# A change to a kernel

A Trainium2 kernel in raw Bass. Each change is traced through the code before it is run; then its result is given, and at the end why.

## The inputs

From the reference program:

~~~python
kernel_name = 'mk_xattn_ffn_d2_seqx_r4_b0ce83'
~~~

The reference program's inputs, by name, type and shape:

~~~text
x: float32 [16, 128, 256]
ctx_768: float32 [16, 128, 192]
L0_xattn_ln1_g: float32 [256]
L0_xattn_ln1_b: float32 [256]
L0_xattn_ln2_g: float32 [192]
L0_xattn_ln2_b: float32 [192]
L0_xattn_Wq: float32 [256, 256]
L0_xattn_bq: float32 [256]
L0_xattn_Wk: float32 [192, 256]
L0_xattn_bk: float32 [256]
L0_xattn_Wv: float32 [192, 256]
L0_xattn_bv: float32 [256]
L0_xattn_Wo: float32 [256, 256]
L0_xattn_bo: float32 [256]
L0_ffn_slot_init: float32 [64, 256]
L0_ffn_slot_scale: float32 [64, 1]
L0_ffn_w1: float32 [128, 512]
L0_ffn_b1: float32 [128]
L0_ffn_w2: float32 [64, 128]
L0_ffn_b2: float32 [64]
L0_ffn_gru_wih: float32 [768, 256]
L0_ffn_gru_whh: float32 [768, 256]
L0_ffn_gru_bih: float32 [768]
L0_ffn_gru_bhh: float32 [768]
L0_ffn_wv: float32 [256, 256]
L0_ffn_bv: float32 [256]
L0_ffn_wo: float32 [256, 256]
L0_ffn_bo: float32 [256]
L0_ffn_tau: float32 [1]
L1_xattn_Wq: float32 [256, 256]
L1_xattn_bq: float32 [256]
L1_xattn_Wk: float32 [192, 256]
L1_xattn_bk: float32 [256]
L1_xattn_Wv: float32 [192, 256]
L1_xattn_bv: float32 [256]
L1_xattn_W1: float32 [256, 512]
L1_xattn_b1: float32 [512]
L1_xattn_W2: float32 [512, 256]
L1_xattn_b2: float32 [256]
L1_ffn_gate_w: float32 [8, 256]
L1_ffn_w13_weight: float32 [8, 1024, 256]
L1_ffn_w2_weight: float32 [8, 256, 512]
~~~

## The kernel

This version passes the check below. Parts that the changes do not touch are left out, as marked.

~~~python
from contextlib import ExitStack
import numpy as np
import concourse.bass as bass
from concourse import mybir
F32 = mybir.dt.float32
ALU = mybir.AluOpType
ACT = mybir.ActivationFunctionType
AXX = mybir.AxisListType.X
P = 128
B, S, D = 16, 128, 256
DC = 192
KD = D // P
GB = 4
GT = GB * S
NG = B // GB
NSLOT, TOPK = 64, 8
NH, HD = 16, 16
HT8 = P // HD
HT4 = HT8 // 2
H1 = 2 * D
NE, INTER = 8, 512
NGRP, NPICK = 4, 2
ROW = D + NE
NT = B * S * NPICK // P + NE - 1
EPS = 1e-5
NEG = -3.0e38
def columns(parts):
    at, out = 0, {}
    for name, n in parts:
        out[name] = (at, n)
# ... lines 31 to 37 stand in the diff
    ("aW1", KD * H1), ("aW2", H1 // P * D), ("gate", KD * NE),
    ("upper", P), ("col_no", P), ("before_group", NGRP * NGRP), ("before_expert", NE * NE), ("tile_start", B), ("tile_no", NT), ("tile_first", NT), ("expert_no", NE),
])
KEEP_A = KEEP["w1"][0]
# ... lines 42 to 49 left out
def build(nc, x_d, ctx_d, ctxT_d, keep_d, fold_d, rows_d, experts_d, xh_d, out_d):
    with ExitStack() as stack:
        def sb(name, shape, dt=F32):
            return stack.enter_context(nc.sbuf_tensor(name, shape, dt))
        def sem(name):
            return stack.enter_context(nc.semaphore(name))
        ps = stack.enter_context(nc.psum_tensor("ps", [P, 8, 512], F32))
# ... lines 57 to 66 left out
        ring = sb("ring", [P, 6 * 1024])
        def kept(name, t=1):
            at, n = KEEP[name]
            v = keep[:, at:at + n]
            return v.rearrange("p (t n) -> p t n", t=t) if t > 1 else v
        def fold(name, t=KD):
            at, n = FOLD[name]
            return ring[:, at:at + n].rearrange("p (t n) -> p t n", t=t)
# ... lines 75 to 78 left out
        ident, ones = kept("ident"), kept("ones")
# ... lines 80 to 99 left out
        V1 = sb("V1", [P, GB, 2, D])
        spare_hf = sb("HF", [P, H1 // P * GT])
        spare_ot = sb("OT", [P, KD * GT])
        def split(v, t):
            return v.rearrange("p (t n) -> p t n", t=t)
        HF, OT, xT0 = split(spare_hf[:, :], H1 // P), split(spare_ot[:, :], KD), split(XT0, KD)
        xT1 = sb("xT1", [P, KD, GT])
        C = split(a[:, 0:GB * DC], GB)
        CH, CT, Q, V = split(b, GB), split(c, KD), split(d, KD), split(e, GB)
        PR, PT = split(f[:, 0:512], GB), split(f[:, 512:1024], GB)
        HT = f[:, 0:512]
        LG, LK, EX, MK = (split(a[:, 256 * n:256 * n + 256], GB) for n in range(4))
        AL, RW = split(b[:, 0:256], GB), b[:, 256:512]
        AT = b[:, 512:1024].rearrange("p (h o n) -> p h o n", h=2, o=2)
        GI, NN = split(c[:, 0:512], KD), split(c[:, 512:1024], KD)
# ... lines 115 to 122 stand in the diff
        mv = {m: sb(f"mv_{m}", [P, GB, 2]) for m in norms}
        var = {m: sb(f"var_{m}", [P, GB]) for m in norms}
        minus_half = sb("minus_half", [P, GB])
        mark = sb("mark", [P, 1])
        nm = sb("nm", [P, GB])
# ... lines 128 to 134 stand in the diff
        hot = ring[:, 0:PICKS * P // 2].bitcast(BF16).rearrange("p (k n) -> p k n", k=PICKS)
        hot_tile = ring[:, PICKS * P // 2:PICKS * P // 2 + PICKS * NT].bitcast(BF16).rearrange("p (k v t) -> p k v t", k=PICKS, v=2)
        cmp1, cmp2 = (V1[:, 2 * h:2 * h + 2, :, :].rearrange("p t o n -> p (t o n)") for h in range(2))
        spare = ([XH3[:, n // 2, n % 2 * P:(n % 2 + 1) * P] for n in range(2 * GB)]
                 + [ring[:, 4864 + P * n:4864 + P * (n + 1)] for n in range(2 * GB)])
        prob, masked, first, second, picked, sums, sums2, total, place, work = (v.rearrange("p (b e) -> p b e", b=B) for v in spare[:10])
        one_hot = ring[:, 4096:4096 + PICKS * NT // 2].bitcast(BF16).rearrange("p (k t) -> p k t", k=PICKS)
# ... lines 142 to 166 left out
        keep_in, fold_in, rows_in = sem("keep_in"), sem("fold_in"), sem("rows_in")
        keep_in2, fold_in2 = sem("keep_in2"), sem("fold_in2")
        x_in, c_in, y_in, stored = (sem(t) for t in ("x_in", "c_in", "y_in", "stored"))
# ... lines 170 to 176 stand in the diff
        v1_zero, half_set = sem("v1_zero"), sem("half_set")
        blank_set, hot_ok, placed = sem("blank_set"), sem("hot_ok"), sem("placed")
        early_in, late_in = ([sem(f"expert_in{n}") for n in range(h * NE // 2, (h + 1) * NE // 2)] for h in range(2))
# ... lines 180 to 186 left out
        out_g, xh_g = (t.rearrange("(g b) p d -> g p b d", b=GB)
                       for t in (v[0:B * S, 0:D].rearrange("(b p) d -> b p d", b=B) for v in (out_d, xh_d)))
        LAST, UNITS = NG - 1, 2 * GB
        AHEAD = 4
        XT_PS, Y_PS = ps[:, 4, 0:D], [ps[:, 5 + u, 0:D] for u in range(2)]
        def tiles_of(eng, step):
            with eng.Fori(0, (NT - 3) // 2) as m:
                step(2 * m + 1, 1, m)
                step(2 * m + 2, 0, m + 1)
        def bank(k):
            return ps[:, k, :]
        def attend_bank(u):
            return 7 if u < UNITS - 1 else 0
        def halves(k, n=2):
            return ps[:, k:k + n, :].rearrange("p t (h n) -> p (t h) n", h=2)
        block = stack.enter_context(nc.Block())
        @block.sync
        def _(sp):
# ... lines 205 to 216 left out
            sp.dma_start(ring[:, 0:FOLD_A], fold_d[:, 0:FOLD_A]).then_inc(fold_in, 16)
            sp.dma_start(ring[:, FOLD_A:FOLD_N], fold_d[:, FOLD_A:FOLD_N]).then_inc(fold_in2, 16)
# ... lines 219 to 223 left out
            with sp.Fori(0, LAST) as n:
# ... lines 225 to 227 left out
            for n in range(NE // 2):
                if n == NE // 2 - 2:
                    sp.wait_ge(s["q1_ps"], NG)
                if n == NE // 2 - 1:
                    sp.wait_ge(s["sc_ps"], UNITS * NG)
                sp.dma_start(experts[:, (NE // 2 + n) * EXP_N:(NE // 2 + n + 1) * EXP_N], experts_d[NE // 2 + n]).then_inc(late_in[n], 16)
            sp.wait_ge(weights_ok, 2)
            sp.dma_start(xh_d[0:B * S, D:ROW].rearrange("(b p) e -> p b e", b=B), prob).then_inc(weights_in, 16)
            sp.wait_ge(added, 16 * NT)
        @block.gpsimd
        def _(pool):
            def root(n, name):
                pool.wait_ge(s["var_" + name], n + 1)
                pool.tensor_tensor(var[name][:, :], var[name][:, :], minus_half[:, :], ALU.pow).then_inc(s["rs_" + name], 1)
            def roots_in(m):
                root(m, "xh")
                pool.memset(CH[:, :, DC:D], 0.0).then_inc(s["ch_pad"], 1)
                root(m, "ch")
            def spread_keys(n, u):
                bb, t = u // 2, u % 2
                if u == 0:
                    pool.wait_ge(s["k"], n + 1)
                if u >= 2:
# ... lines 251 to 256 stand in the diff
            def add_bias(n):
                pool.wait_ge(s["xh3"], n + 1)
                pool.tensor_tensor(X1[:, :, :], X1[:, :, :],
                                   row("ab2").unsqueeze(1).broadcast_to([P, GB, D]), ALU.add).then_inc(s["xb"], 1)
# ... lines 261 to 264 left out
            pool.memset(V1[:, :, :, :], 0.0).then_inc(v1_zero, 1)
# ... lines 266 to 268 left out
            root(0, "xh2")
            root(0, "xh3")
            with pool.Fori(0, LAST) as n:
                spread_keys(n, 0)
                roots_in(n + 1)
# ... lines 274 to 290 stand in the diff
                if not isinstance(t, int) or t >= 2:
                    pool.wait_ge(picked_ok, t - 1)
                    pool.wait_ge(xt_ps, t - 1)
# ... lines 294 to 317 left out
        def _(act):
# ... lines 319 to 321 left out
            def context_turned(m):
                act.wait_ge(s["cT_ps"], m + 1)
                act.copy(CT[:, 0, :], bank(2))
                act.copy(CT[:, 1, :], bank(7)).then_inc(s["cT"], 1)
            def query(m):
                act.wait_ge(s["q_ps"], m + 1)
                for t in range(KD):
                    ins = act.activation(Q[:, t, :], bank(1 + t), ACT.Identity, bias=q_col[:, t:t + 1], scale=kept("ln2_g")[:, t:t + 1])
                ins.then_inc(s["q"], 1)
            def value(m):
                act.wait_ge(s["v_ps"], m + 1)
                act.copy(V, halves(0)).then_inc(s["v"], 1)
            def exp_scores(m):
                act.wait_ge(s["nm"], m + 1)
                for t in range(GB):
                    ins = act.activation(PR[:, t, :], bank(2)[:, t * S:(t + 1) * S], ACT.Exp, bias=nm[:, t:t + 1],
                                         scale=float(D) ** -0.5, accum_out=sm[:, t:t + 1])
                ins.then_inc(s["p"], 1)
            def probs_turned(m):
                act.wait_ge(s["pT_ps"], m + 1)
                act.copy(PT, split(bank(2), GB)).then_inc(s["pT"], 1)
            def rows2_turned(m):
                act.wait_ge(s["xT2_ps"], m + 1)
                act.copy(xT0[:, 0, :], bank(2))
                act.copy(xT0[:, 1, :], bank(0)).then_inc(s["xT2"], 1)
            def hidden(m):
                act.wait_ge(s["h_ps"], m + 1)
                act.activation(HT, bank(1), ACT.Gelu, bias=b1_col[:, 0:1], scale=1.0).then_inc(s["h"], 1)
            def exp_logits(m):
                act.wait_ge(s["top"], m + 1)
                for t in range(GB):
                    ins = act.activation(EX[:, t, :], LG[:, t, :], ACT.Exp, bias=nm[:, t:t + 1], scale=inv_tau[:, 0:1])
                ins.then_inc(s["ex"], 1)
            def shares_turned(m):
                act.wait_ge(s["aT_ps"], m + 1)
                for o in range(2):
                    ins = act.activation(AT[:, :, o, :], bank(0)[:, 0:2 * P].rearrange("p (h n) -> p h n", h=2),
                                         ACT.Copy, scale=kept("half_mask")[:, o:o + 1])
# ... lines 360 to 363 left out
            def candidate(m):
                act.wait_ge(s["n_pre"], m + 1)
                for t in range(KD):
                    ins = act.activation(NN[:, t, :], NN[:, t, :], ACT.Tanh, bias=kept("bih")[:, 4 + t:5 + t], scale=1.0)
                ins.then_inc(s["n_act"], 1)
            def key(n):
                act.wait_ge(s["k_ps"], n + 1)
                for k in range(KD):
                    ins = act.activation(KT[:, k, :], bank(5 + k), ACT.Identity, bias=kept("abk")[:, k:k + 1], scale=1.0)
# ... lines 373 to 376 left out
            def value1(n):
                act.wait_ge(s["v1_ps"], n + 1)
                for o in range(2):
                    half = lambda v: v.rearrange("p t (h n) -> p t h n", n=32)[:, :, :, o * HD:(o + 1) * HD]
                    ins = act.copy(half(V1[:, :, o, :]), half(halves(5)))
                ins.then_inc(s["v1"], 1)
            def query1(n):
                act.wait_ge(s["q1_ps"], n + 1)
                for t in range(KD):
                    ins = act.activation(Q1[:, t, :], bank(3 + t), ACT.Identity, bias=kept("abq")[:, t:t + 1], scale=1.0)
# ... lines 387 to 393 stand in the diff
                    act.wait_ge(s["ot_ps"], UNITS * n + u - 1)
                act.copy(PQ[u % 2], ps[:, 5:7, :].rearrange("p t (h n) -> p (t h) n", h=4)).then_inc(s["pt"], 1)
            def hidden1(n):
                for m in range(H1 // P):
                    act.wait_ge(s["f_ps"], H1 // P * n + m + 1)
                    ins = act.activation(HF[:, m, :], bank(3 + m), ACT.Relu, bias=ab1_col[:, m:m + 1], scale=1.0)
# ... lines 400 to 403 left out
            def gate_logits(n):
                act.wait_ge(s["gl_ps"], n + 1)
                act.copy(gl[:, bass.ds(n * GB, GB), :], split(bank(7)[:, 0:GB * NE], GB)).then_inc(s["gl"], 1)
            def exp_gate(lo, hi):
                act.wait_ge(g_diff, 1 if hi < B else 2)
                act.activation(prob[:, lo:hi], prob[:, lo:hi], ACT.Exp).then_inc(g_exp, 1)
# ... lines 410 to 417 left out
            act.dma_start(out_d[B * S:B * S + P, :], blank[:, 0:D]).then_inc(stored, 16)
            act.dma_start(xh_d[B * S:B * S + P, :], blank[:, :]).then_inc(stored, 16)
# ... lines 420 to 423 left out
            value(0)
            probs_turned(0)
# ... lines 426 to 428 left out
            hidden(0)
            exp_logits(0)
# ... lines 431 to 434 left out
            with act.Fori(0, LAST) as n:
                query1(n)
                rows_turned(n + 1)
                value1(n)
# ... lines 439 to 461 stand in the diff
                gates(n + 1)
                candidate(n + 1)
                key(n + 1)
                rows4_turned(n)
                rows3_turned(n + 1)
                gate_logits(n)
                store(n)
            query1(LAST)
# ... lines 470 to 476 stand in the diff
            gate_logits(LAST)
            store(LAST)
            act.sem_inc(turns, 1)
# ... lines 480 to 491 left out
            def step(t, u, half):
# ... lines 493 to 505 left out
        def _(pe):
            def mm(out, pairs):
                for k, (w, m) in enumerate(pairs):
                    ins = pe.matmul(out, w, m, start=(k == 0), stop=(k == len(pairs) - 1))
                return ins
            def turn(out, t):
                return pe.transpose(out, t, ident)
            def turn_rows(src, banks):
                for k, o in enumerate(banks):
                    for t in range(GB):
                        ins = turn(bank(o)[:, t * S:(t + 1) * S], src[:, t, k * P:(k + 1) * P])
# ... lines 517 to 525 left out
            def query(m):
                pe.wait_ge(s["xT"], m + 1)
                pe.wait_ge(s["cT"], m + 1)
                for h in range(KD):
                    ins = mm(bank(1 + h), [(qk[:, k, h * P:(h + 1) * P], xT0[:, k, :]) for k in range(KD)])
                ins.then_inc(s["q_ps"], 1)
            def value(m):
                pe.wait_ge(s["q"], m + 1)
                for t in range(GB):
                    ins = mm(halves(0)[:, t, :], [(CT[:, k, t * S:(t + 1) * S], vo[:, k, :]) for k in range(KD)])
                ins.then_inc(s["v_ps"], 1)
# ... lines 537 to 542 left out
            def turn_probs(m):
                pe.wait_ge(s["p"], m + 1)
                for t in range(GB):
                    ins = turn(bank(2)[:, t * S:(t + 1) * S], PR[:, t, :])
                ins.then_inc(s["pT_ps"], 1)
# ... lines 548 to 554 left out
            def turn_x2(m):
                pe.wait_ge(s["xh2"], m + 1)
                turn_rows(XH0, (2, 0)).then_inc(s["xT2_ps"], 1)
            def hidden(m):
                pe.wait_ge(s["xT2"], m + 1)
                mm(bank(1), [(w1[:, k, :], xT0[:, k, :]) for k in range(KD)]).then_inc(s["h_ps"], 1)
# ... lines 561 to 565 left out
            def slot_inputs(m):
                pe.wait_ge(s["al"], m + 1)
                mm(bank(2)[:, 0:GB * NSLOT], [(ones, AL.rearrange("p t n -> p (t n)"))]).then_inc(s["ws_ps"], 1)
                for h in range(2):
                    ins = turn(bank(0)[:, h * P:(h + 1) * P], AL[:, 2 * h:2 * h + 2, :].rearrange("p t n -> p (t n)"))
                ins.then_inc(s["aT_ps"], 1)
                for k in range(KD):
                    for t in range(GB):
                        at = (k * GB + t) * NSLOT
                        ins = mm(bank(1)[:, at:at + NSLOT], [(XH0[:, t, k * P:(k + 1) * P], AL[:, t, :])])
                ins.then_inc(s["si_ps"], 1)
            def gates(m):
                pe.wait_ge(s["aT"], m + 1)
                pe.wait_ge(s["gi"], m + 1)
                for g, o in enumerate((0, 2, 1)):
                    for h in range(KD):
                        at = (g * KD + h) * P
                        ins = mm(bank(o)[:, h * 256:(h + 1) * 256], [(kept("wih", KD)[:, k, at:at + P], GI[:, k, :]) for k in range(KD)])
                    ins.then_inc(s["gx_ps"], 1)
            def slot_values(m):
                pe.wait_ge(s["sn"], m + 1)
                for h in range(2):
                    ins = mm(bank(0)[:, h * D:(h + 1) * D], [(SN[:, k, h * P:(h + 1) * P], fvo[:, k, :]) for k in range(KD)])
                ins.then_inc(s["sv_ps"], 1)
            def slot_outputs(m):
                pe.wait_ge(s["sv"], m + 1)
                for t in range(GB):
                    ins = mm(halves(1)[:, t, :], [(AT[:, t // 2, t % 2, :], SV[:, t // 2, :])])
                    if t % 2:
                        ins.then_inc(s["fo_ps"], 1)
            def key(n):
                pe.wait_ge(y_in, 16 * (n + 1))
                for h in range(KD):
                    ins = mm(bank(5 + h), [(kept("aWk", KD)[:, k, h * P:(h + 1) * P], YT[:, k, :]) for k in range(KD)])
# ... lines 600 to 603 left out
            def value1(n):
                pe.wait_ge(s["k"], n + 1)
                for t in range(GB):
                    ins = mm(halves(5)[:, t, :], [(YT[:, k, t * S:(t + 1) * S], kept("aWv", KD)[:, k, :]) for k in range(KD)])
                ins.then_inc(s["v1_ps"], 1)
            def query1(n):
                pe.wait_ge(s["xT3"], n + 1)
                for h in range(KD):
                    ins = mm(bank(3 + h), [(kept("aWq", KD)[:, k, h * P:(h + 1) * P], xT0[:, k, :]) for k in range(KD)])
                ins.then_inc(s["q1_ps"], 1)
            def score1(n, u, at=3, ahead=1):
                bb, t = u // 2, u % 2
                pe.wait_ge(s["kb"], UNITS * n + u + 1)
                if u >= ahead:
                    pe.wait_ge(s["sub"], UNITS * n + u + 1 - ahead)
                elif not u:
                    pe.wait_ge(s["q1"], n + 1)
                for h in range(2):
                    own = slice(P // 2 * h, P // 2 * (h + 1))
# ... lines 623 to 645 stand in the diff
                    pe.wait_ge(s["ot"], UNITS * (n + 1) - (0 if own.stop == GT else 2))
                    for m in range(H1 // P):
                        ins = mm(bank(3 + m)[:, own], [(kept("aW1", KD)[:, k, m * P:(m + 1) * P], OT[:, k, own]) for k in range(KD)])
                        if own.stop == GT:
                            ins.then_inc(s["f_ps"], 1)
            def outputs1(n, half):
                if not half:
                    pe.wait_ge(s["f"], n + 1)
                for t in (2 * half, 2 * half + 1):
                    ins = mm(halves(3)[:, t, :], [(HF[:, k, t * S:(t + 1) * S], kept("aW2", H1 // P)[:, k, :]) for k in range(H1 // P)])
# ... lines 656 to 659 left out
            def gate_logits(n):
                pe.wait_ge(s["xT4"], n + 1)
                for t in range(GB):
                    ins = mm(bank(7)[:, t * NE:(t + 1) * NE], [(xT1[:, k, t * S:(t + 1) * S], kept("gate", KD)[:, k, :]) for k in range(KD)])
# ... lines 664 to 669 left out
            for m in range(KD):
                mm(ps[:, 3, m * D:(m + 1) * D], [(WqT[:, k, m * P:(m + 1) * P], WkT[:, k, :]) for k in range(KD)])
                ins = mm(ps[:, 5, m:m + 1], [(Wq[:, k, m * P:(m + 1) * P], kept("ln1_b")[:, k:k + 1]) for k in range(KD)])
# ... lines 673 to 676 left out
            for m in range(KD):
                ins = mm(ps[:, 7, m:m + 1], [(WkT[:, k, m * P:(m + 1) * P], u_col[:, k:k + 1]) for k in range(KD)])
# ... lines 679 to 681 left out
            for m in range(KD):
                mm(ps[:, 4, m * D:(m + 1) * D], [(WvT[:, k, m * P:(m + 1) * P], Wo[:, k, :]) for k in range(KD)])
                ins = mm(ps[:, 0, m:m + 1], [(Wv[:, k, m * P:(m + 1) * P], kept("ln2_b")[:, k:k + 1]) for k in range(KD)])
            ins.then_inc(fold_ps, 1)
            score(0)
            for m in range(KD):
                mm(ps[:, 6, m * D:(m + 1) * D], [(fold("fwv")[:, k, m * P:(m + 1) * P], fold("fwoT")[:, k, :]) for k in range(KD)])
            pe.wait_ge(fold_ok, 3)
            mm(ps[:, 5, 0:D], [(spread[:, k, :], Wo[:, k, :]) for k in range(KD)]).then_inc(fold_ps, 1)
            value(0)
            turn_probs(0)
            pe.wait_ge(keep_in2, 16)
            pe.wait_ge(fold_ok, 4)
            mm(ps[:, 6, 0:1], [(w1[:, 2 + k, :], slot_mean[:, k:k + 1]) for k in range(KD)])
            mm(ps[:, 3, 0:D], [(spread[:, 2 + k, :], fold("fwoT")[:, k, :]) for k in range(KD)]).then_inc(fold_ps, 1)
# ... lines 697 to 699 left out
            turn_x2(0)
            hidden(0)
            logits(0)
            for m in range(6):
                ins = mm(ps[:, 4, m * NSLOT:(m + 1) * NSLOT], [(fold("whh")[:, k, m * P:(m + 1) * P], slots[:, k, :]) for k in range(KD)])
# ... lines 705 to 710 left out
            for m in range(H1 // P):
                ins = mm(ps[:, 7, m:m + 1], [(kept("aW1", KD)[:, k, m * P:(m + 1) * P], kept("abv")[:, k:k + 1]) for k in range(KD)])
            ins.then_inc(fold_ps, 1)
            turn_x3(0)
            with pe.Fori(0, LAST) as n:
                query1(n)
                turn_x(n + 1)
                score1(n, 0)
                turn_context(n + 1)
                query(n + 1)
# ... lines 721 to 747 stand in the diff
                turn_probs1(n, 7)
                attend1(n, 6)
                attend1(n, 7)
# ... lines 751 to 758 left out
                value1(n + 1)
                turn_x4(n)
                turn_x3(n + 1)
# ... lines 762 to 770 stand in the diff
            attend1(LAST, UNITS - 1)
            hidden1(LAST)
            outputs1(LAST, 0)
            outputs1(LAST, 1)
            turn_x4(LAST)
            gate_logits(LAST)
            pe.wait_ge(picks, 2)
            flat = picked.rearrange("p b e -> p (b e)")
            mm(ps[:, 0, 0:B * NE], [(kept("upper"), flat)])
            mm(ps[:, 1, 0:B * NE], [(ones, flat)]).then_inc(counted, 1)
# ... lines 781 to 789 left out
            def turn_in(t, u, half):
                pe.wait_ge(xi_in[u], 16 * (half + 1))
                if not isinstance(t, int) or t:
                    pe.wait_ge(xt, t)
                for k in range(KD):
                    ins = turn(XT_PS[:, k * P:(k + 1) * P], XI[u][:, k * P:(k + 1) * P])
# ... lines 796 to 804 left out
            def turn_act(t, u):
                pe.wait_ge(act_ok, t + 1)
                for k in range(INTER // P):
                    ins = turn(ps[:, 7, k * P:(k + 1) * P], HA[u][:, k * P:(k + 1) * P])
# ... lines 809 to 817 left out
            def step(t, u, half):
                turn_in(t + 2, u, half + 1)
# ... lines 820 to 836 left out
        def _(dve):
# ... lines 838 to 842 left out
            def gather_stats(name, scale=1.0, eps=EPS):
# ... lines 844 to 847 left out
                dve.tensor_scalar(var[name][:, :], mv[name][:, :, 1], scale, eps, ALU.mult, ALU.add).then_inc(s["var_" + name], 1)
# ... lines 849 to 861 left out
            def most(m):
# ... lines 863 to 865 left out
                dve.tensor_scalar(nm[:, :], nm[:, :], -float(D) ** -0.5, None, ALU.mult).then_inc(s["nm"], 1)
# ... lines 867 to 870 left out
            def add_attention(m):
                dve.wait_ge(s["xv"], m + 1)
                for half in range(2):
                    dve.wait_ge(s["o_ps"], 2 * m + half + 1)
# ... lines 875 to 880 left out
            def top(m):
# ... lines 882 to 889 left out
                dve.tensor_scalar(nm[:, :], m8[:, :, 0], inv_tau[:, 0:1], -1.0, ALU.mult, ALU.mult).then_inc(s["top"], 1)
                settle()
                dve.tensor_tensor(MK, LK, LG, ALU.is_lt)
            def shares(m):
                settle()
                dve.wait_ge(s["ex"], m + 1)
                dve.tensor_tensor(EX, EX, MK, ALU.mult)
# ... lines 897 to 899 left out
                dve.reciprocal(sm[:, :], sm[:, :])
                settle()
                dve.tensor_tensor(AL, EX, sm[:, :].unsqueeze(2).broadcast_to([P, GB, NSLOT]), ALU.mult).then_inc(s["al"], 1)
            def slot_inputs(m):
                dve.wait_ge(s["ws_ps"], m + 1)
                dve.tensor_scalar(RW, bank(2)[:, 0:256], 1e-8, None, ALU.add)
                settle()
                dve.reciprocal(RW, RW)
                settle()
                dve.wait_ge(s["si_ps"], m + 1)
                dve.tensor_tensor(GI, split(bank(1), KD), RW.unsqueeze(1).broadcast_to([P, KD, 256]), ALU.mult).then_inc(s["gi"], 1)
            def per_batch(v):
                return v.rearrange("p (t n) -> p t n", t=GB)
            def for_batches(v):
                return v.unsqueeze(1).broadcast_to([P, GB, NSLOT])
            def gates(m):
                for g, o in enumerate((0, 2)):
                    dve.wait_ge(s["gx_ps"], 3 * m + g + 1)
                    for k in range(KD):
                        ins = dve.tensor_tensor(per_batch(RZ[:, g, k * 256:(k + 1) * 256]), per_batch(bank(o)[:, k * 256:(k + 1) * 256]),
                                                for_batches(gh[:, g * KD + k, :]), ALU.add)
                ins.then_inc(s["rz"], 1)
            def candidate(m):
                dve.wait_ge(s["rz_act"], m + 1)
                for k in range(KD):
                    dve.tensor_tensor(per_batch(NN[:, k, :]), per_batch(RZ[:, 0, k * 256:(k + 1) * 256]), for_batches(gh[:, 4 + k, :]), ALU.mult)
                settle()
                dve.wait_ge(s["gx_ps"], 3 * m + 3)
                dve.tensor_tensor(NN, NN, split(bank(1), KD), ALU.add).then_inc(s["n_pre"], 1)
            def new_slots(m):
                dve.wait_ge(s["n_act"], m + 1)
                for k in range(KD):
                    dve.tensor_tensor(per_batch(DF[:, k, :]), for_batches(slots[:, k, :]), per_batch(NN[:, k, :]), ALU.subtract)
                settle()
                dve.tensor_tensor(DF, DF, split(RZ[:, 1, :], KD), ALU.mult)
                settle()
                dve.tensor_tensor(SN, DF, NN, ALU.add).then_inc(s["sn"], 1)
            def slot_values(m):
                dve.wait_ge(s["sv_ps"], m + 1)
                dve.tensor_tensor(SV, split(bank(0), 2), fvo_row[:, :].unsqueeze(1).broadcast_to([P, 2, D]), ALU.add).then_inc(s["sv"], 1)
            def add_slots(m):
                for half in range(2):
                    own = slice(GB // 2 * half, GB // 2 * (half + 1))
                    dve.wait_ge(s["fo_ps"], 2 * m + half + 1)
                    ins = dve.tensor_tensor(X1[:, own, :], X0[:, own, :], halves(1 + half, 1), ALU.add)
                    settle()
# ... lines 946 to 966 stand in the diff
                    dve.wait_ge(stored, 32 * (n + 1))
                dve.wait_ge(s["y_ps"], 2 * n + half + 1)
                own = slice(GB // 2 * half, GB // 2 * (half + 1))
                dve.tensor_tensor(X4[:, own, :], X1[:, own, :], halves(3 + half, 1), ALU.add)
# ... lines 971 to 973 left out
            def route(lo, hi):
                n_b, part = hi - lo, lambda v: v[:, lo:hi]
                over = lambda v: part(v).unsqueeze(2).broadcast_to([P, n_b, NE])
                in_groups = lambda v: part(v).rearrange("p b (g e) -> p b g e", g=NGRP)
                def ranks(v, n, before, out):
                    one, two_ = (t[:, 0:n_b * n * n].rearrange("p (b e o) -> p b e o", b=n_b, e=n) for t in (cmp1, cmp2))
                    other, own = part(v).unsqueeze(2).broadcast_to([P, n_b, n, n]), part(v).unsqueeze(3).broadcast_to([P, n_b, n, n])
# ... lines 981 to 983 left out
                    dve.tensor_tensor(two_, two_, kept(before, n).unsqueeze(1).broadcast_to([P, n_b, n, n]), ALU.mult)
# ... lines 985 to 992 left out
                dve.tensor_tensor(part(prob), part(gl), over(g_max), ALU.subtract).then_inc(g_diff, 1)
# ... lines 994 to 996 left out
                dve.reciprocal(part(g_max), part(g_max))
                settle()
                dve.tensor_tensor(part(prob), part(prob), over(g_max), ALU.mult)
# ... lines 1000 to 1003 left out
                dve.tensor_scalar(part(g_ok), part(r4), float(NPICK), None, ALU.is_lt)
                settle()
                dve.tensor_tensor(in_groups(masked), in_groups(prob), part(g_ok).unsqueeze(3).broadcast_to([P, n_b, NGRP, NE // NGRP]), ALU.mult)
                settle()
                ranks(masked, NE, "before_expert", work)
                dve.tensor_scalar(part(picked), part(work), float(NPICK), None, ALU.is_lt).then_inc(picks, 1)
# ... lines 1010 to 1012 left out
                dve.tensor_tensor(part(prob), part(masked), part(picked), ALU.mult)
# ... lines 1014 to 1016 left out
                dve.reciprocal(part(w_sum), part(w_sum))
                settle()
                dve.tensor_tensor(part(prob), part(prob), over(w_sum), ALU.mult).then_inc(weights_ok, 1)
# ... lines 1020 to 1026 left out
            for m in range(KD):
                dve.tensor_scalar(qk[:, m, :], ps[:, 3, m * D:(m + 1) * D], kept("ln1_g")[:, m:m + 1], None, ALU.mult)
            folded()
            dve.wait_ge(fold_ps, 2)
            dve.tensor_tensor(q_col[:, :], ps[:, 7, 0:KD], kept("ln2_g"), ALU.mult)
# ... lines 1032 to 1034 left out
            for m in range(KD):
                dve.tensor_scalar(vo[:, m, :], ps[:, 4, m * D:(m + 1) * D], kept("ln2_g")[:, m:m + 1], None, ALU.mult)
            settle()
            for k in range(KD):
                dve.tensor_scalar(spread[:, k, :], ones, w_col[:, k:k + 1], None, ALU.mult)
                dve.tensor_scalar(spread[:, 2 + k, :], ones, kept("fbv")[:, k:k + 1], None, ALU.mult)
            folded()
            dve.wait_ge(rows_in, 16)
            dve.tensor_tensor(slots[:, :, :], fold("slots"), row("slot_scale").unsqueeze(1).broadcast_to([P, KD, NSLOT]), ALU.mult)
            dve.tensor_scalar(inv_tau[:, :], row("tau"), -1.0, None, ALU.mult)
# ... lines 1045 to 1051 left out
            dve.tensor_scalar(slot_mean[:, :], slot_mean[:, :], 1.0 / NSLOT, None, ALU.mult)
            settle()
            dve.reciprocal(inv_tau[:, :], inv_tau[:, :])
            dve.wait_ge(fold_ps, 4)
            dve.tensor_tensor(vo_row[:, :], ps[:, 5, 0:D], row("bo"), ALU.add)
            dve.tensor_copy(fvo[:, :, :], split(ps[:, 6, :], KD))
# ... lines 1058 to 1064 left out
            gather_stats("xh2")
            norm(0, X0, XH0, D, "xh2")
# ... lines 1067 to 1069 left out
            dve.tensor_tensor(gh[:, :, :], ps[:, 4, 0:6 * NSLOT].rearrange("p (m n) -> p m n", m=6),
                              b_rz[:, :].unsqueeze(2).broadcast_to([P, 6, NSLOT]), ALU.add)
# ... lines 1072 to 1080 left out
            dve.tensor_tensor(ab1_col[:, :], ps[:, 7, 0:H1 // P], kept("ab1"), ALU.add)
            with dve.Fori(0, LAST) as n:
                norm_in(n + 1)
                shift(n, 0)
# ... lines 1085 to 1108 stand in the diff
                candidate(n + 1)
                new_slots(n + 1)
                add_outputs(n, 0)
# ... lines 1112 to 1114 left out
                add_slots(n + 1)
                gather_stats("xh3")
                norm(n, X4, XH4, D, "xh4")
# ... lines 1118 to 1127 stand in the diff
            gather_stats("xh4")
            norm(LAST, X4, XH4, D, "xh4")
            route(B - GB, B)
# ... lines 1131 to 1140 left out
            dve.tensor_tensor(c816, here[:, B - 1, :].unsqueeze(2).broadcast_to([P, NE, B]),
                              kept("tile_start").unsqueeze(1).broadcast_to([P, NE, B]), ALU.is_gt)
# ... lines 1143 to 1146 left out
            dve.tensor_tensor(c88, kept("before_expert", NE), n_tiles.unsqueeze(1).broadcast_to([P, NE, NE]), ALU.mult)
# ... lines 1148 to 1151 left out
            dve.tensor_scalar(t_off, t_off, float(P), None, ALU.mult)
            settle()
            ct8 = cmp1[:, 0:NT * NE].rearrange("p (t e) -> p t e", t=NT)
            dve.tensor_tensor(ct8, t_end.unsqueeze(1).broadcast_to([P, NT, NE]), kept("tile_no").unsqueeze(2).broadcast_to([P, NT, NE]), ALU.is_le)
            dve.tensor_tensor(place, here, total, ALU.subtract)
# ... lines 1157 to 1160 left out
            dve.tensor_scalar(e_id[:, :], e_flt, float(NE - 1), None, ALU.min)
            dve.tensor_scalar(e_min, e_flt, float(NE - 1), None, ALU.min)
            dve.tensor_tensor(place, place, t_off.unsqueeze(1).broadcast_to([P, B, NE]), ALU.add)
            settle()
            for k, which in enumerate((first, second)):
                dve.tensor_tensor(work, place, which, ALU.mult)
# ... lines 1167 to 1176 left out
            dve.tensor_tensor(tile_at, at, col_at, ALU.subtract)
            settle()
            dve.tensor_tensor(one_hot, kept("tile_first").unsqueeze(1).broadcast_to([P, PICKS, NT]),
                              tile_at.unsqueeze(2).broadcast_to([P, PICKS, NT]), ALU.is_equal)
            settle()
            dve.tensor_scalar(hot_tile[:, :, 0, :], one_hot, kept("row_next"), None, ALU.mult)
            for k in range(NPICK):
                of_k = slice(k * B, (k + 1) * B)
                dve.tensor_tensor(hot_tile[:, of_k, 1, :], one_hot[:, of_k, :], kept("tile_start").unsqueeze(2).broadcast_to([P, B, NT]), ALU.mult)
            settle()
            for k in range(NPICK):
                dve.tensor_tensor(hot[:, k * B:(k + 1) * B, :], kept("col_no").unsqueeze(1).broadcast_to([P, B, P]),
                                  col_at[:, k * B:(k + 1) * B].unsqueeze(2).broadcast_to([P, B, P]), ALU.is_equal).then_inc(hot_ok, 1)
# ... lines 1190 to 1203 left out
            def pick(t, u, half):
                dve.wait_ge(xi_in[u], 16 * (half + 1))
                dve.tensor_tensor(row_w8[u][:, :], tile_hot[:, bass.ds(t, 1), :].rearrange("p t e -> p (t e)"), XI[u][:, D:ROW], ALU.mult)
# ... lines 1207 to 1209 left out
            def gated(t, u):
                dve.wait_ge(silu, t + 1)
                dve.wait_ge(picked_ok, t + 1)
                dve.scalar_tensor_tensor(HA[u], HA[u], row_w[u][:, 0:1], ps[:, 2 * u + 1, :], ALU.mult, ALU.mult).then_inc(act_ok, 1)
# ... lines 1214 to 1219 left out
            def step(t, u, half):
                pick(t + 2, u, half + 1)
# ... lines 1222 to 1236 left out
def packed(parts, width, arrays):
    out = np.zeros((P, width), np.float32)
    for name, (at, n) in parts.items():
        out[:, at:at + n] = np.reshape(arrays[name], (P, n))
    return out
def tiles(w):
    k = -(-w.shape[0] // P)
    full = np.zeros((k * P, w.shape[1]), w.dtype)
    full[:w.shape[0]] = w
    return full.reshape(k, P, w.shape[1]).transpose(1, 0, 2)
def wide(w, n):
    full = np.zeros((w.shape[0], n), w.dtype)
    full[:, :w.shape[1]] = w
    return full
def kernel(**inputs):
    import concourse.bacc as bacc
    from concourse.bass_utils import run_bass_kernel_spmd
    v = {k: np.asarray(a) for k, a in inputs.items()}
    A, Fn, L, M = (lambda n: v["L0_xattn_" + n]), (lambda n: v["L0_ffn_" + n]), (lambda n: v["L1_xattn_" + n]), (lambda n: v["L1_ffn_" + n])
    col = lambda w: tiles(w.reshape(-1, 1))[:, :, 0]
    half = np.zeros((P, 2, 32), np.float32)
# ... lines 1258 to 1264 stand in the diff
        "aWq": tiles(L("Wq")), "aWk": tiles(L("Wk")), "aWv": tiles(L("Wv")), "aW1": tiles(L("W1")), "aW2": tiles(L("W2")),
        "gate": tiles(M("gate_w").T),
        "upper": np.triu(np.ones((P, P), np.float32), 1),
        "before_group": np.tile(np.tril(np.ones((NGRP, NGRP), np.float32), -1).reshape(1, -1), (P, 1)),
        "before_expert": np.tile(np.tril(np.ones((NE, NE), np.float32), -1).reshape(1, -1), (P, 1)),
        "tile_start": np.tile(P * np.arange(B, dtype=np.float32), (P, 1)), "tile_no": np.tile(np.arange(NT, dtype=np.float32), (P, 1)),
        "expert_no": np.tile(np.arange(NE, dtype=np.float32), (P, 1)),
        "col_no": np.tile(np.arange(P, dtype=np.float32), (P, 1)), "tile_first": np.tile(P * np.arange(NT, dtype=np.float32), (P, 1)),
        "row_next": 1 + np.arange(P, dtype=np.float32), "hole_row": B * S + 1 + np.arange(P, dtype=np.float32),
# ... lines 1274 to 1282 left out
    rows = np.zeros((ROWS_N,), np.float32)
# ... lines 1284 to 1288 left out
    ctxT = tiles(ctx.reshape(B * S, DC).T).reshape(P, KD, NG, GT).transpose(2, 0, 1, 3)
    experts = np.concatenate([
# ... lines 1291 to 1295 left out
    for name, a in arrays.items():
        a = np.ascontiguousarray(a)
        feed["in_" + name] = a
        args.append(nc.dram_tensor("in_" + name, a.shape, mybir.dt.from_np(a.dtype), kind="ExternalInput").ap())
    out = nc.dram_tensor("out_x", (B * S + P, D), F32, kind="ExternalOutput").ap()
    scratch = [nc.dram_tensor(name, shape, F32, kind="Internal").ap()
               for name, shape in (("normed3", (B * S + P, ROW)),)]
    build(nc, *args, *scratch, out)
    r = run_bass_kernel_spmd(nc, [feed], core_ids=[0])
    return r.results[0]["out_x"][:B * S].reshape(B, S, D)
~~~

## The check

Each version is built for the chip and then run in the instruction-level simulator with its race detector on. The run must end, and the outputs must be finite and agree with the reference within bounds. A version can fail by a data race, a semaphore race, a deadlock, NaN or inf, wrong values, a read of memory that it has not written, or a refusal by the build. The simulator fills memory that was never written with NaN and refuses most reads of bytes that still belong to an earlier tile.

## Change 1, to the kernel above

~~~diff
--- before.py
+++ after.py
@@ -31,7 +31,7 @@
         at += n
     return out, at
 KEEP, KEEP_N = columns([
-    ("ident", P), ("ones", P), ("ones_half", 2 * 32), ("head_mask", HT4), ("half_mask", 2),
+    ("ident", P), ("ones", P), ("head_mask", HT4), ("half_mask", 2),
     ("ln1_g", KD), ("ln1_b", KD), ("ln2_g", KD), ("ln2_b", KD), ("bq", KD), ("bv", KD),
     ("b1", 1), ("bih", 6), ("bhh", 6), ("fbv", KD), ("abq", KD), ("abk", KD), ("abv", KD), ("ab1", H1 // P), ("row_next", 1), ("hole_row", 1),
     ("w1", 4 * P), ("w2", NSLOT), ("wih", KD * 3 * D), ("aWq", KD * D), ("aWk", KD * D), ("aWv", KD * D),
@@ -115,8 +115,8 @@
         RZ = split(d, 2)
         DF, SN = split(e[:, 0:512], KD), split(e[:, 512:1024], KD)
         SV = split(f[:, 512:1024], 2)
-        KB = [split(ring[:, 1024 * n:1024 * n + HT4 * S], HT4) for n in range(2)]
-        PP = [split(ring[:, 1024 * n:1024 * n + 1024], HT8) for n in range(2, 4)]
+        KB = [split(ring[:, 512 * n:512 * n + HT4 * S], HT4) for n in range(2)]
+        PP = [split(ring[:, 1024 * n:1024 * n + 1024], HT8) for n in range(1, 4)]
         PQ = [split(ring[:, 1024 * n:1024 * n + 1024], HT8) for n in range(4, 6)]
         norms = ("xh", "ch", "xh2", "xh3", "xh4")
         stat = {m: sb(f"stat_{m}", [P, GB, 6]) for m in norms}
@@ -128,7 +128,7 @@
         sm = sb("sm", [P, GB])
         m8 = sb("m8", [P, GB, 8])
         mx = [sb(f"mx{n}", [P, HT8]) for n in range(2)]
-        rc = [sb(f"rc{n}", [P, P]) for n in range(2)]
+        es, rc = ([sb(f"{m}{n}", [P, HT8]) for n in range(3)] for m in ("es", "rc"))
         gl = sb("gl", [P, B, NE])
         PICKS = NPICK * B
         BF16 = mybir.dt.bfloat16
@@ -170,7 +170,7 @@
         names = ("xh xv ch ch_pad xT_ps xT cT_ps cT q_ps q v_ps v s_ps nm p pT_ps pT o_ps "
                  "xh2 xT2_ps xT2 h_ps h lg_ps top ex al aT_ps aT ws_ps si_ps gi gx_ps rz rz_act n_pre n_act sn sv_ps sv fo_ps x2 "
                  "xh3 xb xT3_ps xT3 k_ps k v1_ps v1 q1_ps q1 f_ps f y_ps xh4 xT4_ps xT4 gl_ps gl "
-                 "kb sc_ps sub exp pt_ps pt ot_ps ot")
+                 "kb sc_ps sub exp over pn pt_ps pt ot_ps ot")
         names += "".join(f" var_{m} rs_{m}" for m in norms)
         s = {n: sem("s_" + n) for n in names.split()}
         fold_ps, fold_ok = sem("fold_ps"), sem("fold_ok")
@@ -251,6 +251,9 @@
                     pool.wait_ge(s["sc_ps"], UNITS * n + u - 1)
                 pool.tensor_tensor(KB[u % 2], KT[:, t, bb * S:(bb + 1) * S].unsqueeze(1).broadcast_to([P, HT4, S]),
                                    kept("head_mask").unsqueeze(2).broadcast_to([P, HT4, S]), ALU.mult).then_inc(s["kb"], 1)
+            def scale(n, u):
+                pool.wait_ge(s["over"], UNITS * n + u + 1)
+                pool.tensor_tensor(PP[u % 3], PP[u % 3], rc[u % 3][:, :].unsqueeze(2).broadcast_to([P, HT8, S]), ALU.mult).then_inc(s["pn"], 1)
             def add_value_row(m):
                 pool.wait_ge(s["xh"], m + 1)
                 pool.tensor_tensor(X0, X0, vo_row[:, :].unsqueeze(1).broadcast_to([P, GB, D]), ALU.add).then_inc(s["xv"], 1)
@@ -274,17 +277,29 @@
                 spread_keys(n, 1)
                 spread_keys(n, 2)
                 add_value_row(n + 1)
+                scale(n, 0)
                 spread_keys(n, 3)
+                scale(n, 1)
                 spread_keys(n, 4)
+                scale(n, 2)
                 spread_keys(n, 5)
+                root(n + 1, "xh2")
+                scale(n, 3)
                 spread_keys(n, 6)
-                root(n + 1, "xh2")
+                scale(n, 4)
                 spread_keys(n, 7)
+                scale(n, 5)
+                scale(n, 6)
+                scale(n, 7)
                 add_bias(n)
                 root(n, "xh4")
                 root(n + 1, "xh3")
             for u in range(UNITS):
                 spread_keys(LAST, u)
+                if u >= 2:
+                    scale(LAST, u - 2)
+            scale(LAST, UNITS - 2)
+            scale(LAST, UNITS - 1)
             add_bias(LAST)
             root(LAST, "xh4")
             def fetch(t, u):
@@ -387,7 +402,9 @@
                 ins.then_inc(s["q1"], 1)
             def exp1(n, u):
                 act.wait_ge(s["sub"], UNITS * n + u + 1)
-                act.activation(PP[u % 2], PP[u % 2], ACT.Exp, scale=float(HD) ** -0.5).then_inc(s["exp"], 1)
+                for h in range(HT8):
+                    ins = act.activation(PP[u % 3][:, h, :], PP[u % 3][:, h, :], ACT.Exp, scale=float(HD) ** -0.5, accum_out=es[u % 3][:, h:h + 1])
+                ins.then_inc(s["exp"], 1)
             def probs1_turned(n, u):
                 act.wait_ge(s["pt_ps"], UNITS * n + u + 1)
                 if u >= 2:
@@ -439,23 +456,26 @@
                 context_turned(n + 1)
                 exp1(n, 0)
                 query(n + 1)
-                probs1_turned(n, 0)
                 exp1(n, 1)
                 exp_scores(n + 1)
+                value(n + 1)
+                exp1(n, 2)
+                probs1_turned(n, 0)
+                probs_turned(n + 1)
+                exp1(n, 3)
                 probs1_turned(n, 1)
-                value(n + 1)
-                probs_turned(n + 1)
-                for u in (2, 3, 4):
-                    exp1(n, u)
-                    probs1_turned(n, u)
+                exp1(n, 4)
+                probs1_turned(n, 2)
+                exp1(n, 5)
+                probs1_turned(n, 3)
                 rows2_turned(n + 1)
-                exp1(n, 5)
+                exp1(n, 6)
+                probs1_turned(n, 4)
+                hidden(n + 1)
+                exp1(n, 7)
                 probs1_turned(n, 5)
-                hidden(n + 1)
-                exp1(n, 6)
+                exp_logits(n + 1)
                 probs1_turned(n, 6)
-                exp1(n, 7)
-                exp_logits(n + 1)
                 probs1_turned(n, 7)
                 hidden1(n)
                 shares_turned(n + 1)
@@ -470,7 +490,10 @@
             value1(LAST)
             for u in range(UNITS):
                 exp1(LAST, u)
-                probs1_turned(LAST, u)
+                if u >= 2:
+                    probs1_turned(LAST, u - 2)
+            probs1_turned(LAST, UNITS - 2)
+            probs1_turned(LAST, UNITS - 1)
             exp_gate(0, B - GB)
             hidden1(LAST)
             rows4_turned(LAST)
@@ -623,23 +646,22 @@
                     ins = mm(bank(at + h), [(Q1[own, t, bb * S:(bb + 1) * S], KB[u % 2][own, :, :].rearrange("p h n -> p (h n)"))])
                 ins.then_inc(s["sc_ps"], 1)
             def turn_probs1(n, u):
-                pe.wait_ge(s["exp"], UNITS * n + u + 1)
+                pe.wait_ge(s["pn"], UNITS * n + u + 1)
                 if u:
                     pe.wait_ge(s["pt"], UNITS * n + u)
                 else:
                     pe.wait_ge(s["v1"], n + 1)
                 for h in range(HT8):
-                    ins = turn(ps[:, 5 + h // 4, h % 4 * S:(h % 4 + 1) * S], PP[u % 2][:, h, :])
+                    ins = turn(ps[:, 5 + h // 4, h % 4 * S:(h % 4 + 1) * S], PP[u % 3][:, h, :])
                 ins.then_inc(s["pt_ps"], 1)
             def attend1(n, u):
                 bb, t = u // 2, u % 2
                 pe.wait_ge(s["pt"], UNITS * n + u + 1)
-                if 0 < u < UNITS - 1:
-                    pe.wait_ge(s["ot"], UNITS * n + u)
+                if 2 <= u < UNITS - 1:
+                    pe.wait_ge(s["ot"], UNITS * n + u - 1)
                 for st in range(4):
-                    out = ps[32 * st:32 * st + 32, attend_bank(u), :]
-                    mm(out[:, 0:S], [(V1[:, bb, o, 32 * (4 * t + st):32 * (4 * t + st) + 32], PQ[u % 2][:, 2 * st + o, :]) for o in range(2)])
-                    ins = mm(out[:, S:2 * S], [(kept("ones_half", 2)[:, o, :], PQ[u % 2][:, 2 * st + o, :]) for o in range(2)])
+                    out = ps[32 * st:32 * st + 32, attend_bank(u), u % 2 * S:(u % 2 + 1) * S]
+                    ins = mm(out, [(V1[:, bb, o, 32 * (4 * t + st):32 * (4 * t + st) + 32], PQ[u % 2][:, 2 * st + o, :]) for o in range(2)])
                 ins.then_inc(s["ot_ps"], 1)
             def hidden1(n):
                 for own in (slice(0, GT - S), slice(GT - S, GT)):
@@ -721,27 +743,27 @@
                 score1(n, 1)
                 score(n + 1)
                 value(n + 1)
+                score1(n, 2)
                 turn_probs1(n, 0)
-                score1(n, 2)
+                turn_probs(n + 1)
+                score1(n, 3)
                 turn_probs1(n, 1)
                 attend1(n, 0)
-                turn_probs(n + 1)
-                score1(n, 3)
                 attend(n + 1)
+                score1(n, 4)
                 turn_probs1(n, 2)
                 attend1(n, 1)
-                score1(n, 4)
+                score1(n, 5)
                 turn_probs1(n, 3)
                 attend1(n, 2)
-                score1(n, 5)
+                turn_x2(n + 1)
+                score1(n, 6)
                 turn_probs1(n, 4)
-                turn_x2(n + 1)
                 attend1(n, 3)
-                score1(n, 6)
+                hidden(n + 1)
+                score1(n, 7)
                 turn_probs1(n, 5)
                 attend1(n, 4)
-                hidden(n + 1)
-                score1(n, 7)
                 logits(n + 1)
                 turn_probs1(n, 6)
                 attend1(n, 5)
@@ -762,9 +784,10 @@
                 gate_logits(n)
             query1(LAST)
             score1(LAST, 0, 3, 2)
+            score1(LAST, 1, 0, 2)
             for u in range(UNITS):
-                if u + 1 < UNITS:
-                    score1(LAST, u + 1, 0 if u % 2 == 0 else 3, 2)
+                if u + 2 < UNITS:
+                    score1(LAST, u + 2, 0 if u % 2 else 3, 2)
                 turn_probs1(LAST, u)
                 if u:
                     attend1(LAST, u - 1)
@@ -946,21 +969,23 @@
                     for t in range(GB)[own]:
                         dve.bn_stats(stat["xh3"][:, t, :], X1[:, t, :])
                 ins.then_inc(s["x2"], 1)
+            def one_over(n, u):
+                dve.wait_ge(s["exp"], UNITS * n + u + 1)
+                dve.reciprocal(rc[u % 3][:, :], es[u % 3][:, :]).then_inc(s["over"], 1)
             def shift(n, u, at=3):
                 sc = ps[:, at:at + 2, :].rearrange("p t (h n) -> p (t h) n", h=4)
                 dve.wait_ge(s["sc_ps"], UNITS * n + u + 1)
                 dve.tensor_reduce(mx[u % 2][:, :], sc, AXX, ALU.max)
-                settle()
-                if u >= 2:
-                    dve.wait_ge(s["pt_ps"], UNITS * n + u - 1)
-                dve.tensor_tensor(PP[u % 2], sc, mx[u % 2][:, :].unsqueeze(2).broadcast_to([P, HT8, S]), ALU.subtract).then_inc(s["sub"], 1)
-            def divide(n, u):
+                if u:
+                    one_over(n, u - 1)
+                settle()
+                if u >= 3:
+                    dve.wait_ge(s["pt_ps"], UNITS * n + u - 2)
+                dve.tensor_tensor(PP[u % 3], sc, mx[u % 2][:, :].unsqueeze(2).broadcast_to([P, HT8, S]), ALU.subtract).then_inc(s["sub"], 1)
+            def leave(n, u):
                 bb, t = u // 2, u % 2
                 dve.wait_ge(s["ot_ps"], UNITS * n + u + 1)
-                o = attend_bank(u)
-                dve.reciprocal(rc[u % 2][:, :], bank(o)[:, S:2 * S])
-                settle()
-                dve.tensor_tensor(OT[:, t, bb * S:(bb + 1) * S], bank(o)[:, 0:S], rc[u % 2][:, :], ALU.mult).then_inc(s["ot"], 1)
+                dve.tensor_copy(OT[:, t, bb * S:(bb + 1) * S], bank(attend_bank(u))[:, t * S:(t + 1) * S]).then_inc(s["ot"], 1)
             def add_outputs(n, half):
                 if not half:
                     dve.wait_ge(s["xb"], n + 1)
@@ -1085,24 +1110,25 @@
                 shift(n, 1)
                 most(n + 1)
                 shift(n, 2)
-                divide(n, 0)
                 over_sum(n + 1)
                 shift(n, 3)
+                leave(n, 0)
                 add_attention(n + 1)
-                divide(n, 1)
                 gather_stats("xh2")
                 shift(n, 4)
                 norm(n + 1, X0, XH0, D, "xh2")
-                divide(n, 2)
+                leave(n, 1)
                 shift(n, 5)
-                divide(n, 3)
+                leave(n, 2)
                 shift(n, 6)
-                divide(n, 4)
+                leave(n, 3)
                 shift(n, 7)
+                one_over(n, 7)
+                leave(n, 4)
                 top(n + 1)
-                divide(n, 5)
-                divide(n, 6)
-                divide(n, 7)
+                leave(n, 5)
+                leave(n, 6)
+                leave(n, 7)
                 shares(n + 1)
                 slot_inputs(n + 1)
                 gates(n + 1)
@@ -1118,10 +1144,11 @@
                 norm(n + 1, X1, XH3, D, "xh3")
             for u in range(UNITS):
                 shift(LAST, u, 0 if u % 2 else 3)
-                if u >= 2:
-                    divide(LAST, u - 2)
-            divide(LAST, UNITS - 2)
-            divide(LAST, UNITS - 1)
+                if u >= 4:
+                    leave(LAST, u - 4)
+            one_over(LAST, UNITS - 1)
+            for u in range(UNITS - 4, UNITS):
+                leave(LAST, u)
             route(0, B - GB)
             add_outputs(LAST, 0)
             add_outputs(LAST, 1)
@@ -1258,7 +1285,7 @@
     half[:, 0, :HD] = 1
     half[:, 1, HD:] = 1
     keep = packed(KEEP, KEEP_N, {
-        "ident": np.eye(P, dtype=np.float32), "ones": np.ones((P, P), np.float32), "ones_half": half,
+        "ident": np.eye(P, dtype=np.float32), "ones": np.ones((P, P), np.float32),
         "head_mask": np.tile(np.kron(np.eye(HT4, dtype=np.float32), np.ones((HD, 1), np.float32)), (2, 1)),
         "half_mask": np.kron(np.eye(2, dtype=np.float32), np.ones((NSLOT, 1), np.float32)),
         "w1": tiles(Fn("w1").T), "w2": Fn("w2").T, "wih": tiles(Fn("gru_wih").T),
~~~

### Trace

1. Hunks in order.
- KEEP: drops `ones_half` (64 columns); every later offset moves with it.
- Ring: `KB` goes to columns 0:512 and 512:1024, `PP` becomes three buffers at 1024, 2048 and 3072, and `PQ` stays at 4096 and 5120.
- Tiles: `es` and `rc`, three each of [P, 8]. Semaphores: `over` and `pn`.
- Pool: new `scale(n, u)` multiplies `PP[u % 3]` by `rc[u % 3]`. It is placed in the loop and the tail, and `root(n + 1, "xh2")` moves two places earlier.
- ACT: `exp1` becomes eight activations with `accum_out` into `es`. `probs1_turned` runs two units behind.
- PE: `turn_probs1` waits on `pn`. `attend1` writes columns `u % 2 * S` of `attend_bank(u)`, drops the ones matmul, and waits `ot >= 8n + u - 1` from u = 2. The order shifts and the tail scores run two ahead.
- DVE: `one_over` is added, `shift` waits `pt_ps` three units back, and `leave` (a copy) replaces `divide`. Order and tail change.
- Host: the `ones_half` array is dropped.

2. Ring extents. `KB` holds HT4*S = 512 columns, so 0:512 and 512:1024. `PP` holds 8*128 = 1024, so 1024:2048, 2048:3072 and 3072:4096. `PQ` is 4096:6144. The ring has 6144 columns, and nothing overlaps. Late users (`hot`, `work`, `place`) are written by DVE after `leave(LAST, 7)`, whose `ot_ps` wait covers the last PE reads. Fold reads by engines in left-out lines cannot be seen. PE and DVE finish their fold work before their loops in program order. `ones_half` has no other printed user. Closed on the printed lines.

3. `PP` reuse: may `shift(n, 3)` overwrite `PP[0]` while unit 0 is still in use? It waits `pt_ps >= 8n + 1`, which means `turn_probs1(n, 0)` is complete, and that waited `pn`, hence the Pool multiply, hence `over`, hence `exp`. For u = 7, `PP[1]` waits `pt_ps >= 8n + 5`, the turn of unit 4. At the next trip `PP[0]` was last used by unit 6; `leave(n, 7)` waits `ot_ps >= 8n + 8`, after all turns. The buffers are ordered.

4. `es` and `rc`. `exp1(n, 3)` writes `es[0]` after `sub` of unit 3. `one_over(n, 0)` ran in `shift(n, 1)`, ahead of the `settle()` there and of that subtract. `one_over(n, 3)` writes `rc[0]` in `shift(n, 4)`, after `shift(n, 3)` waited for unit 0's turn, itself after `scale(n, 0)`. Unit 7 has its own `one_over(n, 7)`. `over` and `pn` rise once per unit from one engine each, so waits of 8n + u + 1 match.

5. Legality and values. `scale` touches SBUF only, as the Trainium skill's GPSIMD page requires (no PSUM access). `exp_scores` uses `accum_out` per slice in the same form. Partition is the query and the middle axis the head, so dividing `PP` rows before the transpose gives the same softmax. `es` is fp32 [P, 8], and `leave` copies fp32 PSUM to SBUF on VectorE. Unit 7 (t = 1) writes bank 0 columns 128:256, and `leave` reads `t * S` = 128:256. Values agree.

6. Deadlock in the loop.
- `turn_probs1(n, 0)` needs `over` of unit 0 (inside `shift(n, 1)`) and Pool past `add_value_row`, which needs `xh`; both come earlier.
- `attend1(n, 2)` needs `ot >= 8n + 1`: `leave(n, 0)` follows `shift(n, 3)`, which needs score 3 and turn 0, both issued earlier.
- `attend1(n, 3)` needs `leave(n, 1)`, behind the `xh2` norm. Pool's `root(n + 1, "xh2")` sits after `spread_keys(n, 5)`, which needs score 3 only, and `var_xh2` comes before `shift(n, 4)`.
- `turn_probs1(n, 7)` needs `pt` of unit 6, behind `exp_logits`, behind `top`, behind `logits`, which PE issued before turn 6.
- `attend1(n, 6)` needs `leave(n, 4)`, placed before `top`.

No cycle appears on these lines.

7. Deadlock in the tail. `attend1(LAST, 2)` is at PE trip u = 3 and waits for `leave(LAST, 0)`, after `shift(LAST, 4)`. Score 4 was issued at u = 2 and turn 1 at u = 1, so it is reached. `attend1(LAST, 5)` at u = 6 needs `leave` 3 after `shift` 7; score 7 was issued at u = 5 and turn 4 at u = 4. `attend1(LAST, 6)` needs `leave` 4 after `one_over` 7, and ACT issues exp 7 before turning 5. Score unit u + 2 uses bank 0 for odd u, and `shift` reads 0 for odd units. The parities match, and `sub` at distance 2 guards each bank pair.

8. PSUM bank 7: what orders `attend1(n, 1)` against `leave(n, 0)`? The old line waited `ot >= 8n + u` for 0 < u < 7, so DVE had left the bank before the next write. The new line is `if 2 <= u < UNITS - 1: pe.wait_ge(s["ot"], UNITS * n + u - 1)`. For u = 1 there is no `ot` wait.
Unit 0 writes bank 7 columns 0:128 and raises `ot_ps` to 8n + 1. `leave(n, 0)` may then read bank 7 columns 0:128 over all 128 partitions. Meanwhile `attend1(n, 1)` writes bank 7 columns 128:256 in all four quadrants.
Indirect order: before `attend1(n, 1)` PE waits `sub` of unit 3 (score 4), `pn` of unit 2 and `pt` of unit 1. The DVE parts of these come from `shift(n, 3)` or earlier, and `leave(n, 0)` stands after `shift(n, 3)`. Nothing puts the read before the write. In the other direction `leave(n, 0)` waits only for unit 0's `ot_ps`. The two are unordered.

9. Is this harmful when the columns are disjoint? The bytes do not overlap, and a `start` clears bits rather than data, so values in memory stand. But the Trainium skill's PSUM page states that TensorE writing and VectorE reading one bank in one quadrant at once raises a collision, disjoint columns included, and returns wrong data to the reader. The rule it gives is to guard by bank and quadrant, not by address.
The pattern repeats at a middle unit: `attend1(n, 4)` waits `ot >= 8n + 3`, leaving `leave(n, 3)` free to read columns 128:256 while columns 0:128 are written. At u = 6, `leave(n, 5)` is likewise open. Unit 7 escapes through bank 0. In the tail `leave` lags by four units, so `attend1(LAST, 4)` against `leave(LAST, 3)` is open too.

10. Other banks. Scores in 3 and 4 are guarded by `sub`. Turns in 5 and 6 are guarded by `pt`. `attend1(n, 0)` follows the `cT` wait in `query`, which covers ACT's read of bank 7. `attend1(n, 7)` on bank 0 comes after the `xT2` wait in `hidden`. The banks of `attend` and `logits` are left out.

11. Weighing. Buffers, counts, values and progress all hold on the printed lines. The remaining fault is bank 7, shared between PE writes and DVE reads with the guard loosened by one unit; the lack of order holds on every schedule. The doubt is whether the detector judges by bank or by bytes, since the bytes are disjoint. The forecast is a PSUM bank conflict reported as a data race, first between `attend1(0, 1)` and `leave(0, 0)`.

Verdict before the run: it fails with a data race (chance of passing: 35 in 100).

### Result

The version failed with a data race.

~~~text
PsumBankConflict: PSUM bank conflict (core 0): PE WRITE(ps) and the earlier DVE READ(ps) both use PSUM bank 7, partitions 0-31, and nothing orders them: the earlier instruction is DVE instruction #163 and engine PE is only synchronized with DVE instructions through #162.
Prior Instruction I-2419 : DVE TensorCopy wait:S[s_ot_ps]>=R[DVE_tmp_2380] out=[dt.float32@OT_set:[[1024, 128], [1, 128]]] in=[dt.float32@ps_set+3584:[[4096, 128], [1, 128]]]  update:S[s_ot]++1
Current Instruction I-1101 :  PE Matmult wait:S[s_pt]>=R[PE_tmp_1008] out=[dt.float32@ps_set+3712:[[4096, 32], [1, 128]]] in=[dt.float32@ring_set+5120:[[6144, 128], [1, 128]], dt.float32@V1_set+128:[[2048, 128], [1, 32]]] start_tensor_calc=True stop_tensor_calc=False tile_size=(128, 32) tile_position=(0, 0) 
~~~

## Trying a fix

Step 8 found it. PE's write at `ps_set+3712` is `attend1` of unit 1, with `V1_set+128` and `ring_set+5120`; the DVE read at `ps_set+3584` is `leave` of unit 0. Restoring the previous unit's `ot` wait also closes the middle and tail pairs of step 9.

~~~diff
--- before.py
+++ after.py
@@ -658,6 +658,6 @@
                 bb, t = u // 2, u % 2
                 pe.wait_ge(s["pt"], UNITS * n + u + 1)
-                if 2 <= u < UNITS - 1:
-                    pe.wait_ge(s["ot"], UNITS * n + u - 1)
+                if 0 < u < UNITS - 1:
+                    pe.wait_ge(s["ot"], UNITS * n + u)
                 for st in range(4):
                     out = ps[32 * st:32 * st + 32, attend_bank(u), u % 2 * S:(u % 2 + 1) * S]
~~~

Every write of units 1 to 6 now follows the previous `leave`; unit 7 uses bank 0. The risk is a deadlock. In the loop `attend1(n, 6)` needs `leave(n, 5)` behind `top`, whose `logits` are issued earlier. In the tail `attend1(LAST, 4)` needs `leave(LAST, 3)` after `shift(LAST, 7)`, whose scores are issued in the same PE trip, before it. No cycle appears. Left-out bank users could still hide a second fault. Chance of passing: 88 in 100.

The patched version passed the check.

The run confirms the cause in step 8 and shows no second fault behind it; the patched version was not run on a chip. The patch cures the fault: each write of units 1 to 6 now follows the copy of the unit before. It gives up the overlap of a write with that copy, in the loop and in the tail, and keeps the rest of the change. The tail wait had no run of its own.

## Why change 1 failed

The rule that decides the case is on the PSUM page of the Trainium skill: accesses of two engines to PSUM must be kept apart per bank and quadrant, not per address. Before the change, `if 0 < u < UNITS - 1:` with `UNITS * n + u` made PE wait until DVE had read the unit before. A chip would be exposed too: the page measured collisions at disjoint columns, with error status 1004 and readers mostly getting wrong data (not run here).

The trace in hindsight. Step 8 decided it: it traced the indirect waits only as far as `shift(n, 3)`, just ahead of `leave(n, 0)`. Step 9 gave the bank rule. The result settles the doubt in step 11: the detector judges by bank, not by bytes. The other open pairs that step 9 named, in the loop and in the tail, were not reported by the failing run; the patched version closes them by the restored wait. Its run also ended under the stricter wait, so no deadlock came of it; steps 6 and 7 had traced progress for the looser wait. Steps 2 and 10 rested partly on left-out lines: the fold reads, `attend` and `logits`.

To carry over. When a change loosens a wait between engines that share a PSUM bank, check that each TensorE write is ordered, before or after, against every VectorE or ScalarE access to the same bank and quadrant, whatever the columns.
